# A change to a kernel

A Trainium2 kernel in raw Bass. Each change is traced through the code before it is run; then its result is given, and at the end why.

## The inputs

The reference program's inputs, by name, type and shape:

~~~text
x: float32 [8, 256, 512]
ctx_2048: float32 [8, 256, 512]
mask_BxS2_bk0: bool [8, 256]
L0_ffn_gate_w: float32 [512, 1536]
L0_ffn_up_w: float32 [512, 1536]
L0_ffn_down_w: float32 [1536, 512]
L0_ffn_gate_scale: float32 [1536]
L0_ffn_up_scale: float32 [1536]
L0_ffn_down_scale: float32 [512]
L1_xattn_Wh: float32 [4, 128, 128]
L1_xattn_wg_w: float32 [512, 512]
L1_xattn_wo_w: float32 [512, 512]
L1_xattn_gn_gamma: float32 [512]
L1_xattn_gn_beta: float32 [512]
L1_ffn_gate_w: float32 [8, 512]
L1_ffn_w1: float32 [8, 512, 704]
L1_ffn_w2: float32 [8, 352, 512]
L1_ffn_sw1: float32 [352, 512]
L1_ffn_sw2: float32 [352, 512]
L1_ffn_sw3: float32 [512, 352]
~~~

## The kernel

This version passes the check below. Parts that the changes do not touch are left out, as marked.

~~~python
import concourse.bass as bass
from concourse import mybir
from contextlib import ExitStack
def build_decoder_pair(nc, x_in, ctx_in, mask_in, l0_gate, l0_up, l0_down, l0_gscale, l0_uscale, l0_dscale,
                       wh_in, wg_in, wo_in, gamma_in, beta_in, router_in, w1_in, w2_in, sw1_in, sw2_in, sw3_in,
                       decay_in, out):
    F32, F16 = mybir.dt.float32, mybir.dt.float16
    U8, U32, I32 = mybir.dt.uint8, mybir.dt.uint32, mybir.dt.int32
    ALU, ACT, AX = mybir.AluOpType, mybir.ActivationFunctionType, mybir.AxisListType
    P = 128
    BATCH, SEQ, DIM = x_in.shape
    CTX = ctx_in.shape[1]
    ROWT = SEQ // P
    TILES = BATCH * ROWT
    TOK = BATCH * SEQ
    KC = DIM // P
    GT = 4
    GW = GT * P
    GROUPS = TILES // GT
    FFN = l0_gate.shape[1]
    FC = FFN // P
    QW = 3 * DIM
    SCALE = float(DIM) ** -0.5
# ... lines 24 to 26 left out
    EXPERTS = w1_in.shape[0]
    HID = w2_in.shape[1]
    HC = [P, P, HID - 2 * P]
    UNIT = 2 * HID + 3 * P
# ... lines 31 to 36 left out
    with ctx_stack as top:
# ... lines 38 to 44 left out
        def done(s, n):
            return n + 1 + next(free for t, free in free_at_start.values() if t is s)
        def room(s, n):
            return n + 1
        ident = sb(top, "ident", [P, P], F32)
        x_res = sb(top, "x_res", [P, TILES, DIM], F32)
        xn = sb(top, "xn", [P, GT, DIM], F32)
        stats = sb(top, "stats", [P, GT, 6], F32)
        meanvar = sb(top, "meanvar", [P, GT, 2], F32)
        vareps = sb(top, "vareps", [P, GT], F32)
        rstd = sb(top, "rstd", [P, GT], F32)
# ... lines 56 to 64 left out
        xT_hi = sb(top, "xT_hi", [P, KC, TOK], F16)
        xT_lo = sb(top, "xT_lo", [P, KC, TOK], F16)
        with ExitStack() as pairs:
            pair = [pairs.enter_context(nc.psum_tensor(f"pair{i}", [P, 2, 512], F32)) for i in range(4)]
        bank = [top.enter_context(nc.psum_tensor(f"bank{i}", [P, 512], F32)) for i in range(8)]
        ffn_w = ExitStack()
        RAW = 3
        raw = sb(ffn_w, "raw", [P, RAW, QW], F32)
        expo = sb(ffn_w, "expo", [P, QW], F32)
        wq = sb(ffn_w, "wq", [P, FC, QW], F16)
        gscale = sb(ffn_w, "gscale", [P, FC], F32)
        uscale = sb(ffn_w, "uscale", [P, FC], F32)
# ... lines 77 to 94 left out
        silu = sb(ffn, "silu", [P, 2, GW], F32)
        fused = sb(ffn, "fused", [P, 2, GW], F32)
# ... lines 97 to 108 left out
        wh_lo = sb(ret, "wh_lo", [P, HEADS, P], F16)
# ... lines 110 to 152 left out
        before = sb(moe, "before", [P, P], F16)
# ... lines 154 to 191 left out
        loads = [sem(f"loads{i}") for i in range(max(BATCH, EXPERTS))]
        batches_loaded = sem("batches_loaded")
        a_stats, a_meanvar, a_vareps, a_rstd, a_xn = (sem("a_" + n) for n in ("stats", "meanvar", "vareps", "rstd", "xn"))
# ... lines 195 to 198 left out
        a_scores, a_masked, a_probs, a_probsT_psum, a_probsT, a_readout, a_rinv, a_resid = (
            sem("a_" + n, 1) for n in ("scores", "masked", "probs", "probsT_psum", "probsT", "readout", "rinv", "resid"))
        out_stored = sem("out_stored")
        weights_loaded, c_hi, c_lo = sem("weights_loaded"), sem("c_hi"), sem("c_lo")
# ... lines 203 to 206 left out
        g_stats, g_meanvar, g_vareps, g_rstd = (sem("g_" + n) for n in ("stats", "meanvar", "vareps", "rstd"))
# ... lines 208 to 211 left out
        def norm_sems(t):
            return {n: sem(f"{t}_{n}", free) for n, free in (("stats", 0), ("meanvar", 0), ("vareps", 0), ("rstd", 0),
                                                             ("xn", 0), ("xT_psum", 1), ("hi", 0), ("lo", 1))}
        nb = norm_sems("b")
        nr = norm_sems("r")
        nd = norm_sems("d")
# ... lines 218 to 226 left out
        d_gate_ps, d_up_ps, d_silu = (sem("d_" + n) for n in ("gate_ps", "up_ps", "silu"))
# ... lines 228 to 235 left out
        y_added = sem("y_added")
        ring_loaded = [sem(f"ring_loaded{i}") for i in range(RAW)]
        scales_loaded = sem("scales_loaded")
        w_step = sem("w_step")
        w_quant = sem("w_quant", 1)
# ... lines 241 to 246 stand in the diff
            return l0_up.rearrange("(k p) f -> p k f", p=P)[:, :, i * P:(i + 1) * P]
        waits_passed = sem("waits_passed")
        def hold(engine, semaphore, value):
            engine.wait_ge(semaphore, value)
            engine.sem_inc(waits_passed, 1)
        def sw_units():
            for t in range(2):
                for k in range(KC):
                    at = slice(t * HID, (t + 1) * HID)
                    yield bank[(t * KC + k) % 4][:, 0:HID], sw_split[:, k, 0, at], sw_split[:, k, 1, at]
            for c, rows in enumerate(HC):
                at = slice(2 * HID + c * P, 2 * HID + (c + 1) * P)
                yield (bank[(2 * KC + c) % 4][0:rows, :].rearrange("r (k n) -> r k n", n=P),
                       sw_split[0:rows, :, 0, at], sw_split[0:rows, :, 1, at])
            yield (bank[(2 * KC + len(HC)) % 4][:, 0:KC * EXPERTS].rearrange("p (k e) -> p k e", e=EXPERTS),
# ... lines 262 to 264 left out
        def _(sp):
            for s, free in free_at_start.values():
                if free:
                    sp.sem_inc(s, free)
# ... lines 269 to 271 left out
            for b in range(BATCH):
                sp.dma_start(x_res[:, ROWT * b:ROWT * (b + 1), :], xv[b]).then_inc(loads[b], 16)
                sp.dma_start(ctx_nat[:, ROWT * b:ROWT * (b + 1), :], cv[b]).then_inc(loads[b], 16)
            sp.dma_start(gscale[:], l0_gscale.rearrange("(c p) -> p c", p=P),
                         allow_slow_non_contiguous=True).then_inc(scales_loaded, 16)
            sp.dma_start(uscale[:], l0_uscale.rearrange("(c p) -> p c", p=P),
                         allow_slow_non_contiguous=True).then_inc(scales_loaded, 16)
            sp.dma_start(dscale[:], l0_dscale.partition_broadcast(P)).then_inc(scales_loaded, 16)
            def load_raw(i):
                slot = i % RAW
                rv = raw[:, slot, 0:2 * DIM].rearrange("p (t k f) -> p t k f", t=2, f=P)
                sp.dma_start(rv[:, 0], gate_chunk(i)).then_inc(ring_loaded[slot], 16)
                sp.dma_start(rv[:, 1], up_chunk(i)).then_inc(ring_loaded[slot], 16)
                sp.dma_start(raw[:, slot, 2 * DIM:QW], l0_down[i * P:(i + 1) * P, :]).then_inc(ring_loaded[slot], 16)
            for i in range(RAW):
                load_raw(i)
            def store_unit(e2, u):
                slot, k = u % 2, u % KC
# ... lines 290 to 307 stand in the diff
                    slot, k = u % 2, u % KC
                    sp.wait_ge(u_lo, room(u_lo, e2 * 8 + u))
                    w1e = w1_in.rearrange("(a b) (k p) f -> p b k a f", b=2, p=P)[:, u // KC, k, e2]
                    w2e = w2_in.rearrange("(a b) i n -> b i a n", b=2)[u // KC, :, e2, k * P:(k + 1) * P]
                    sp.dma_start(unit_f32[:, slot, 0:2 * HID], w1e).then_inc(u_loaded[slot], 16)
                    sp.dma_start(unit_f32[:, slot, 2 * HID:2 * HID + 2 * P].rearrange("p (c n) -> p c n", n=P),
                                 w2e[0:2 * P].rearrange("(c p) n -> p c n", p=P)).then_inc(u_loaded[slot], 16)
                    sp.dma_start(unit_f32[0:HC[2], slot, 2 * HID + 2 * P:UNIT], w2e[2 * P:HID]).then_inc(u_loaded[slot], 16)
# ... lines 316 to 318 left out
            sp.wait_ge(b_resid, TILES)
# ... lines 320 to 335 left out
            for e in range(2):
                sp.dma_start(experts[:, EXPERTS - 1 - e, :].rearrange("p (k u) -> p k u", k=KC),
                             split_w[e].rearrange("k p u -> p k u")).then_inc(loads[e], 16)
            def load_tile(i, slot, lap):
                if lap is not None:
                    sp.wait_ge(t_xT, i - XR + 1)
                sp.dma_start(xg[:, slot, :], sorted_x[bass.ds(i * P, P), :]).then_inc(ring_loaded[slot], 16)
            def store_tile(i, slot):
                sp.wait_ge(t_ycopy, done(t_ycopy, i))
                sp.dma_start(sorted_y[bass.ds(i * P, P), :], ty[:, slot, :]).then_inc(t_y_stored[slot], 16)
# ... lines 346 to 355 left out
            ov = out.rearrange("b (j p) d -> p (b j) d", p=P)
            for t in range(TILES):
                sp.wait_ge(y_added, TOP_K * t + TOP_K)
                sp.dma_start(ov[:, t, :], x_res[:, t, :]).then_inc(out_stored, 16)
            sp.wait_ge(out_stored, 16 * TILES)
        @block.gpsimd
        def _(pool):
            pool.memset(ident[:], 0.0).then_inc(ident_zero, 1)
# ... lines 364 to 366 left out
            pool.affine_select(out=ident[:], in_=ident[:], compare_op=ALU.not_equal, fill=1.0, base=0,
                               pattern=[[-1, P]], channel_multiplier=1).then_inc(ident_ready, 1)
            pool.wait_ge(half_ready, 1)
            def inverse_deviation(n, s_meanvar, s_vareps, s_rstd, width):
                hold(pool, s_meanvar, n + 1)
                pool.tensor_scalar(vareps[:, 0:width], meanvar[:, 0:width, 1], LN_EPS, None, ALU.add).then_inc(s_vareps, 1)
                pool.wait_ge(s_vareps, n + 1)
                pool.tensor_tensor(rstd[:, 0:width], vareps[:, 0:width], minus_half[:, 0:width], ALU.pow).then_inc(s_rstd, 1)
            with pool.Fori(0, BATCH) as b:
                pool.wait_ge(batches_loaded, b + 1)
                pool.wait_ge(a_ctxT_psum, room(a_ctxT_psum, b))
                pool.tensor_copy(ctx_stage[:], ctx_nat[:, bass.ds(ROWT * b, ROWT), :]).then_inc(a_ctx_staged, 1)
# ... lines 379 to 388 stand in the diff
            with pool.Fori(0, HEADS) as h:
                pool.wait_ge(c_scores, room(c_scores, h))
                pool.tensor_copy(wh_head[:], wh_f32[:, h, :]).then_inc(c_head, 1)
            def group_deviation(t):
                pool.wait_ge(g_vareps, t + 1)
                pool.tensor_tensor(gn_rstd[:, bass.ds(t, 1)], gn_vareps[:, bass.ds(t, 1)], minus_half[:, 0:1], ALU.pow).then_inc(g_rstd, 1)
            def gamma_beta(t):
                pool.wait_ge(g_ynorm, t + 1)
                pool.tensor_tensor(y_gamma[:], y_norm[:], gamma[:], ALU.mult).then_inc(g_ygamma, 1)
                pool.wait_ge(g_z, room(g_z, t))
                hold(pool, g_ygamma, done(g_ygamma, t))
                pool.tensor_tensor(y[:], y_gamma[:], beta[:], ALU.add).then_inc(g_y, 1)
# ... lines 401 to 403 left out
            with pool.Fori(0, TILES - 2) as t:
# ... lines 405 to 407 left out
            with pool.Fori(0, GROUPS) as g:
                inverse_deviation(g, nd["meanvar"], nd["vareps"], nd["rstd"], GT)
# ... lines 410 to 422 left out
            for t in range(TILES):
                for c in range(TOP_K):
                    at = c * TILES + t
# ... lines 426 to 430 left out
            for e in range(EXPERTS):
                pool.wait_ge(loads[e], 48)
                pool.sem_inc(experts_loaded, 1)
            for i in range(XR):
                pool.wait_ge(t_y_stored[i], 16 * (SLOTS // XR + 1))
            for n in range(TOP_K * TILES):
# ... lines 437 to 439 left out
                at = c * TILES + t
# ... lines 441 to 444 left out
        def _(pe):
# ... lines 446 to 469 left out
            def transpose_probs(b):
                pe.wait_ge(a_probs, done(a_probs, b))
                pe.wait_ge(a_probsT, room(a_probsT, b))
                for m in range(CTX // P):
                    for j in range(ROWT):
                        last = pe.transpose(bank[5][:, m * SEQ + j * P:m * SEQ + (j + 1) * P],
                                            probs[:, j, m * P:(m + 1) * P], ident[:])
                last.then_inc(a_probsT_psum, 1)
            def read_out(b):
                pe.wait_ge(a_probsT, done(a_probsT, b))
                pe.wait_ge(a_resid, room(a_resid, b))
# ... lines 481 to 489 left out
            with pe.Fori(1, BATCH - 1) as b:
                score(b)
                transpose_inputs(b + 1)
                read_out(b - 1)
                transpose_probs(b)
            score(BATCH - 1)
            read_out(BATCH - 2)
            transpose_probs(BATCH - 1)
# ... lines 498 to 545 stand in the diff
                    pe.wait_ge(c_copied, room(c_copied, h * 12 + i))
                    for n, (w, part) in enumerate(((wh_hi, xT_hi), (wh_hi, xT_lo), (wh_lo, xT_hi))):
                        last = pe.matmul(bank[i][:], w[:, h, :], part[:, h, i * GW:(i + 1) * GW],
                                         start=(n == 0), stop=(n == 2))
                    last.then_inc(c_proj, 1)
                pe.wait_ge(c_head, h + 1)
                for i in range(GROUPS):
# ... lines 553 to 555 left out
                for i in range(GROUPS):
                    pe.wait_ge(c_copied, done(c_copied, h * 12 + 4 + i))
                    for j in range(GT):
                        last = pe.transpose(bank[i][:, j * P:(j + 1) * P], kT[:, (GT * i + j) * P:(GT * i + j + 1) * P], ident[:])
                    last.then_inc(c_proj, 1)
                pe.wait_ge(c_masked, room(c_masked, h))
                for b in range(BATCH):
                    pe.matmul(bank[4][:, 0:SEQ], kT[:, b * SEQ:b * SEQ + P], qT[:, b * SEQ:(b + 1) * SEQ],
                              start=(b == 0), stop=(b == BATCH - 1))
                for b in range(BATCH):
# ... lines 566 to 612 left out
            for g in range(GROUPS):
                pe.wait_ge(nd["xn"], g + 1)
                pe.wait_ge(nd["lo"], room(nd["lo"], g))
# ... lines 616 to 619 left out
                last.then_inc(nd["xT_psum"], 1)
            pe.wait_ge(nd["lo"], done(nd["lo"], GROUPS - 1))
# ... lines 622 to 692 left out
            def tile_transpose(i, slot, lap):
                pe.wait_ge(ring_loaded[slot], 16 * lap + (48 * (FC // RAW) + 16))
# ... lines 695 to 698 left out
            def tile_up(i, room_of):
                pe.wait_ge(t_xlo, done(t_xlo, i))
                pe.wait_ge(t_h, room(t_h, i))
                for k in range(KC):
                    for part, w in ((xgT_hi, 0), (xgT_hi, 1), (xgT_lo, 0)):
                        at = (2 * k + w) * UNIT
# ... lines 705 to 751 left out
        def _(act):
            def copy_inputs(b):
# ... lines 754 to 756 left out
                act.activation(xnT0[:].rearrange("p k (j c) -> p j k c", c=P), pv, ACT.Copy).then_inc(a_xnT, 1)
                act.wait_ge(a_ctxT_psum, done(a_ctxT_psum, b))
                act.activation(ctxT[:, :, bass.ds(b * CTX, CTX)].rearrange("p k (j c) -> p j k c", c=P),
                               pair[1][:].rearrange("p j (k c) -> p j k c", c=P), ACT.Copy).then_inc(a_ctxT, 1)
            def exponentials(b):
# ... lines 762 to 764 left out
                for j in range(ROWT):
                    last = act.activation(probs[:, j, :], scores_sb[:, j, :], ACT.Exp, bias=negmax[:, j:j + 1],
                                          scale=SCALE, accum_out=rowsum[:, j:j + 1])
                last.then_inc(a_probs, 1)
            def copy_probsT(b):
                act.wait_ge(a_probsT_psum, done(a_probsT_psum, b))
                act.wait_ge(a_readout, room(a_readout, b))
                act.activation(probsT[:].rearrange("p m s -> p (m s)"), bank[5][:], ACT.Copy).then_inc(a_probsT, 1)
            copy_inputs(0)
            with act.Fori(0, BATCH - 1) as b:
                copy_inputs(b + 1)
                exponentials(b)
# ... lines 777 to 816 stand in the diff
                act.activation(wgo_hi[:, i], wgo_f32[:, i], ACT.Copy, scale=WS).then_inc(c_hi, 1)
            with act.Fori(0, HEADS) as h:
                act.wait_ge(c_scores, room(c_scores, h))
                for i in range(3 * GROUPS):
                    if i == 2 * GROUPS:
                        act.wait_ge(c_o_ps, room(c_o_ps, 4 * h + 3))
                    act.wait_ge(c_proj, h * 12 + i + 1)
                    at = slice(i % GROUPS * GW, (i % GROUPS + 1) * GW)
                    dst = (qT[:, at], kT[:, at], v[:].rearrange("p t e -> p (t e)")[:, at])[i // GROUPS]
                    act.activation(dst, bank[i % GROUPS][:], ACT.Copy, scale=1.0 / WS if i < GROUPS else 1.0).then_inc(c_copied, 1)
            def relu_gate(t):
                act.wait_ge(g_w_ps, t + 1)
                act.wait_ge(g_z, room(g_z, t))
                act.activation(w_relu[:], bank[0][:], ACT.Relu, scale=1.0 / WS).then_inc(g_w, 1)
            def split_z(t):
                act.wait_ge(g_zT_ps, done(g_zT_ps, t))
                act.wait_ge(g_wo, room(g_wo, t))
                act.activation(zT_hi[:].rearrange("p k c -> p (k c)"), bank[1][:], ACT.Copy).then_inc(g_hi, 1)
            relu_gate(0)
            with act.Fori(0, TILES - 1) as t:
                relu_gate(t + 1)
# ... lines 838 to 844 stand in the diff
            act.wait_ge(d_route, 2)
            act.activation(prob[:], prob[:], ACT.Exp).then_inc(d_exp, 1)
            for m in range(GROUPS):
                for c in range(4):
                    if c < 3:
# ... lines 850 to 852 left out
                        act.activation(hg[0:rows, q % 2, :], bank[q % 2][0:rows, :], ACT.Silu, scale=1.0 / WS).then_inc(d_silu, 1)
                    if c:
# ... lines 855 to 858 left out
                        act.activation(hT_hi[0:rows, m % 2, c - 1, :], hp[0:rows, q % 2, :], ACT.Copy).then_inc(d_hhi, 1)
            act.wait_ge(d_acc, done(d_acc, TILES - 1))
            act.wait_ge(d_scattered, 16 * TOP_K * TILES)
            for e in range(2, EXPERTS):
                act.dma_start(experts[:, EXPERTS - 1 - e, :].rearrange("p (k u) -> p k u", k=KC),
                              split_w[e].rearrange("k p u -> p k u")).then_inc(loads[e], 16)
            def tile_x_hi(i):
                act.wait_ge(t_xT, i + 1)
                act.activation(xgT_hi[:].rearrange("p k c -> p (k c)"), bank[0][:], ACT.Copy).then_inc(t_xhi, 1)
            def tile_silu(i):
                act.wait_ge(t_gu, i + 1)
                act.wait_ge(t_h, room(t_h, i))
                act.activation(tg[:], bank[1][:, 0:HID], ACT.Silu, scale=1.0 / WS).then_inc(t_silu, 1)
            def tile_h_hi(i):
                act.wait_ge(t_hT, done(t_hT, i))
                act.activation(thT_hi[:].rearrange("p k c -> p (k c)"), bank[3][:, 0:3 * P], ACT.Copy).then_inc(t_hhi, 1)
            def tile_y(i, slot, lap):
                act.wait_ge(t_y, i + 1)
                act.wait_ge(t_y_stored[slot], 16 * lap + 16)
                act.activation(ty[:, slot, :], bank[4][:], ACT.Copy, scale=1.0 / WS).then_inc(t_ycopy, 1)
# ... lines 879 to 882 left out
            with act.Fori(0, SLOTS // XR - 1) as lap:
                for s in range(XR):
                    i = lap * XR + (s + 1)
                    tile_silu(i)
                    tile_x_hi(i + 1)
                    tile_y(i - 1, s, lap)
# ... lines 889 to 893 left out
                tile_y(i - 1, (i - 1) % XR, (i - 1) // XR)
                tile_h_hi(i)
            tile_y(SLOTS - 1, (SLOTS - 1) % XR, (SLOTS - 1) // XR)
        @block.vector
        def _(dve):
# ... lines 899 to 905 stand in the diff
                hold(dve, a_stats, ROWT * b + ROWT)
# ... lines 907 to 912 stand in the diff
                    last = dve.tensor_scalar(xn0[:, j, :], x_res[:, ROWT * b + j, :], meanvar[:, j, 0:1],
                                             rstd[:, j:j + 1], ALU.subtract, ALU.mult)
                last.then_inc(a_xn, 1)
            def mask_and_max(b):
                dve.wait_ge(a_scores, done(a_scores, b))
                dve.wait_ge(a_probs, room(a_probs, b))
                mb = maskbias[:, b, :]
                for j in range(ROWT):
                    last = dve.tensor_tensor(scores_sb[:, j, :], bank[4][:, j * CTX:(j + 1) * CTX], mb, ALU.add)
# ... lines 922 to 925 left out
                dve.tensor_scalar(negmax[:], rowmax[:], -SCALE, None, ALU.mult).then_inc(a_negmax, 1)
            def inverse_sums(b):
# ... lines 928 to 930 left out
                dve.tensor_scalar(rscale[:], rinv[:], valid[:, bass.ds(b, 1)], None, ALU.mult).then_inc(a_rscale, 1)
            def add_readout(b):
                dve.wait_ge(a_rscale, b + 1)
                dve.wait_ge(a_readout, done(a_readout, b))
                for j in range(ROWT):
                    t = ROWT * b + j
# ... lines 937 to 1018 stand in the diff
                dve.wait_ge(b_down, done(b_down, FC * g + FC - 1))
                for i in range(GT):
                    t = GT * g + i
# ... lines 1022 to 1041 stand in the diff
            for i in range(2):
                dve.scalar_tensor_tensor(wgo_lo[:, i], wgo_f32[:, i], WS, wgo_hi[:, i], ALU.mult, ALU.subtract).then_inc(c_lo, 1)
            oT = ctxT[:].rearrange("p h (b j e) -> p h b j e", j=ROWT, e=P)
            dve.wait_ge(filled, 3)
            with dve.Fori(0, HEADS) as h:
                dve.wait_ge(c_scores, done(c_scores, h))
                dve.tensor_tensor(scaled[:, 0:SEQ], bank[4][:, 0:SEQ], decay[:, 0, h, :], ALU.mult)
                dve.tensor_tensor(scaled[:, SEQ:], bank[5][:, 0:P], decay[:, 1, h, P:SEQ], ALU.mult).then_inc(c_masked, 1)
                dve.wait_ge(c_masked, done(c_masked, h))
                dve.wait_ge(c_o_ps, room(c_o_ps, 4 * h + 3))
                dve.tensor_scalar(floored[:], scaled[:], -1.0, 1.0, ALU.mult, ALU.max).then_inc(c_scaled, 1)
# ... lines 1053 to 1055 left out
                for j in range(ROWT):
                    for half in range(2):
                        o = 2 * j + half
                        dve.wait_ge(c_o_ps, done(c_o_ps, 4 * h + o))
                        dve.tensor_copy(oT[:, h, 4 * half:4 * half + 4, j, :],
                                        bank[6 + half][:].rearrange("p (b e) -> p b e", e=P)).then_inc(c_o_copied, 1)
            o_tile = ctxT[:].rearrange("p h (t e) -> p t h e", e=P)
            def group_stats(t):
                dve.bn_stats(gn_stats[:], o_tile[:, t]).then_inc(g_stats, 1)
                hold(dve, g_stats, t + 1)
                dve.bn_aggr(gn_meanvar[:], gn_stats[:]).then_inc(g_meanvar, 1)
                dve.wait_ge(g_meanvar, t + 1)
                dve.tensor_copy(gn_mean[:, bass.ds(t, 1)], gn_meanvar[:, 0:1])
                dve.tensor_scalar(gn_vareps[:, bass.ds(t, 1)], gn_meanvar[:, 1:2], GN_EPS, None, ALU.add).then_inc(g_vareps, 1)
            def group_normalise(t):
                dve.wait_ge(g_rstd, t + 1)
                dve.wait_ge(g_ygamma, room(g_ygamma, t))
                dve.tensor_scalar(y_norm[:].rearrange("p (h e) -> p h e", e=P), o_tile[:, t], gn_mean[:, bass.ds(t, 1)],
                                  gn_rstd[:, bass.ds(t, 1)], ALU.subtract, ALU.mult).then_inc(g_ynorm, 1)
            def gate_product(t):
# ... lines 1076 to 1078 left out
                dve.tensor_tensor(z[:], w_relu[:], y[:], ALU.mult).then_inc(g_z, 1)
            def split_z_lo(t):
                dve.wait_ge(g_hi, t + 1)
                dve.tensor_tensor(zT_lo[:].rearrange("p k c -> p (k c)"), bank[1][:], zT_hi[:].rearrange("p k c -> p (k c)"),
                                  ALU.subtract).then_inc(g_lo, 1)
            def add_output(t):
                dve.wait_ge(g_wo, done(g_wo, t))
                dve.scalar_tensor_tensor(x_res[:, t, :], bank[2][:], 1.0 / WS, x_res[:, t, :], ALU.mult, ALU.add).then_inc(g_resid, 1)
# ... lines 1087 to 1109 left out
            for g in range(GROUPS):
                for i in range(GT):
                    dve.bn_stats(stats[:, i, :], x_res[:, GT * g + i, :]).then_inc(nd["stats"], 1)
                dve.wait_ge(nd["stats"], GT * g + GT)
                for i in range(GT):
                    last = dve.bn_aggr(meanvar[:, i, :], stats[:, i, :])
                last.then_inc(nd["meanvar"], 1)
                dve.wait_ge(nd["rstd"], g + 1)
                for i in range(GT):
# ... lines 1119 to 1125 stand in the diff
            steps = [0]
            def route(instruction):
                instruction.then_inc(d_route, 1)
                steps[0] += 1
                dve.wait_ge(d_route, steps[0])
# ... lines 1131 to 1136 left out
            route(dve.tensor_scalar(rank[:], logits, 1.0 / WS, None, ALU.mult))
            dve.tensor_reduce(prob_max[:], rank[:], AX.X, ALU.max).then_inc(d_weights, 1)
            dve.wait_ge(d_weights, 1)
            route(dve.tensor_tensor(prob[:], rank[:], prob_max[:].unsqueeze(2).broadcast_to(per_tile), ALU.subtract))
            dve.wait_ge(d_exp, 1)
            route(dve.tensor_reduce(prob_sum[:], prob[:], AX.X, ALU.add))
            route(dve.reciprocal(prob_max[:], prob_sum[:]))
            route(dve.tensor_tensor(prob[:], prob[:], prob_max[:].unsqueeze(2).broadcast_to(per_tile), ALU.mult))
# ... lines 1145 to 1155 left out
            dve.tensor_tensor(expert_w[:], prob[:], prob_max[:].unsqueeze(2).broadcast_to(per_tile), ALU.mult).then_inc(d_weights, 1)
            dve.wait_ge(d_weights, 2)
            def shared_hidden(m):
                for c in range(4):
                    if c < 3:
# ... lines 1161 to 1164 left out
                        dve.scalar_tensor_tensor(hp[0:rows, q % 2, :], bank[2 + q % 2][0:rows, :], 1.0 / WS, hg[0:rows, q % 2, :],
                                                 ALU.mult, ALU.mult).then_inc(d_prod, 1)
                    if c:
                        rows, q = HC[c - 1], m * 3 + c - 1
                        dve.wait_ge(d_hhi, q + 1)
                        dve.tensor_tensor(hT_lo[0:rows, m % 2, c - 1, :], hp[0:rows, q % 2, :],
                                          hT_hi[0:rows, m % 2, c - 1, :], ALU.subtract).then_inc(d_hlo, 1)
            def shared_add(m):
                for i in range(GT):
                    t = m * GT + i
                    dve.wait_ge(d_y_ps, done(d_y_ps, m * GT + i))
                    dve.scalar_tensor_tensor(x_res[:, t, :], bank[4 + i][:], 1.0 / WS, x_res[:, t, :],
                                             ALU.mult, ALU.add).then_inc(d_acc, 1)
# ... lines 1178 to 1202 left out
            dve.tensor_scalar(tile_expert_i[:, 0], tile_expert[:], -1.0, EXPERTS - 1.0, ALU.mult, ALU.add).then_inc(d_tile_expert, 1)
            dve.tensor_scalar(tile_expert_i[:, 1], tile_expert[:], 1.0, None, ALU.add).then_inc(d_tile_expert, 1)
# ... lines 1205 to 1208 left out
            def tile_x_lo(i):
                dve.wait_ge(t_xhi, i + 1)
                dve.tensor_tensor(xgT_lo[:].rearrange("p k c -> p (k c)"), bank[0][:], xgT_hi[:].rearrange("p k c -> p (k c)"),
                                  ALU.subtract).then_inc(t_xlo, 1)
            def tile_product(i):
                dve.wait_ge(t_silu, i + 1)
                dve.wait_ge(t_hT, room(t_hT, i))
                dve.scalar_tensor_tensor(th[:, 0:HID], bank[2][:, 0:HID], 1.0 / WS, tg[:], ALU.mult, ALU.mult).then_inc(t_h, 1)
            def tile_h_lo(i):
                dve.wait_ge(t_hhi, i + 1)
                dve.tensor_tensor(thT_lo[:].rearrange("p k c -> p (k c)"), bank[3][:, 0:3 * P],
                                  thT_hi[:].rearrange("p k c -> p (k c)"), ALU.subtract).then_inc(t_hlo, 1)
# ... lines 1221 to 1242 left out
def decay_table(heads, seq, head_dim):
# ... lines 1244 to 1246 left out
    expo = idx[None, :] - idx[:, None]
# ... lines 1248 to 1269 left out
~~~

## The check

Each version is built for the chip and then run in the instruction-level simulator with its race detector on. The run must end, and the outputs must be finite and agree with the reference within bounds. A version can fail by a data race, a semaphore race, a deadlock, NaN or inf, wrong values, a read of memory that it has not written, or a refusal by the build. The simulator fills memory that was never written with NaN and refuses most reads of bytes that still belong to an earlier tile. The race detector takes semaphore waits and drains, with what follows from them, as order. Queue order serves between TensorE's matmuls and transposes, except in the row-tile case below; on another engine it does not order a compute instruction's write after an earlier compute instruction's read, whatever the distance. It also counts as data races, when nothing orders them, two engines on one PSUM bank and 32-partition quadrant, reads included; two matmuls from different row tiles of one tiling mode into one bank and quadrant; and two Pool instructions in which different Q7 cores both read or both write the same 16 partitions, the cores being counted from each operand's start partition. A wait on an engine's compute instruction covers its earlier compute instructions. Most reads of SBUF or PSUM bytes last written under another tensor's name are refused, padding included.

## Change 1, to the kernel above

~~~diff
--- before.py
+++ after.py
@@ -241,6 +241,19 @@
         b_gate_ps, b_up_ps, b_silu, b_flo, b_resid = (sem("b_" + n) for n in ("gate_ps", "up_ps", "silu", "flo", "resid"))
         b_fused, b_fhi, b_down = sem("b_fused", 2), sem("b_fhi", 2), sem("b_down", FR)
         b_scaled = sem("b_scaled", GT)
+        AFTER_B, AFTER_C = (4, 5), (8, 9)
+        def ffn_items(g, b_rows, c_rows):
+            n = 0 if isinstance(g, int) and g == 0 else g * (FC + 4) - 2
+            i = 0
+            for c in range(FC):
+                yield "chunk", c, n, i % 2
+                n, i = n + 1, i + 1
+                if b_rows and c in AFTER_B:
+                    yield "b", AFTER_B.index(c), n, i % 2
+                    n, i = n + 1, i + 1
+                if c_rows and c in AFTER_C:
+                    yield "c", AFTER_C.index(c), n, i % 2
+                    n, i = n + 1, i + 1
         def gate_chunk(i):
             return l0_gate.rearrange("(k p) f -> p k f", p=P)[:, :, i * P:(i + 1) * P]
         def up_chunk(i):
@@ -290,18 +303,20 @@
                 sp.wait_ge(u_lo, done(u_lo, e2 * 8 + u))
                 dst = split_w.rearrange("(a b) k p u -> b k p a u", b=2)[u // KC, k, :, e2]
                 sp.dma_start(dst, unit_split[:, slot].rearrange("p s u -> p (s u)")).then_inc(u_stored[slot], 16)
+            for b in range(BATCH):
+                sp.wait_ge(loads[b], 32)
+                sp.sem_inc(batches_loaded, 1)
+            for slot in range(RAW):
+                sp.wait_ge(ring_loaded[slot], 48)
+                sp.sem_inc(batches_loaded, 1)
+            for i in range(RAW, FC):
+                sp.wait_ge(w_quant, done(w_quant, i - RAW))
+                load_raw(i)
             sp.wait_ge(filled, 1)
             for i in range(3):
                 n = SLOTS // 3
                 sp.dma_start(sorted_x[i * n * P:(i + 1) * n * P, :].rearrange("(a p) d -> p a d", p=P),
                              zeros[:].unsqueeze(1).broadcast_to([P, n, DIM])).then_inc(d_filled, 16)
-            for b in range(BATCH):
-                sp.wait_ge(loads[b], 32)
-                sp.sem_inc(batches_loaded, 1)
-            for i in range(RAW, FC):
-                sp.wait_ge(w_quant, done(w_quant, i - RAW))
-                load_raw(i)
-            ov = out.rearrange("b (j p) d -> p (b j) d", p=P)
             sp.wait_ge(filled, 2)
             with sp.Fori(0, EXPERTS * KC // 8) as e2:
                 for u in range(8):
@@ -379,10 +394,15 @@
                 inverse_deviation(b, a_meanvar, a_vareps, a_rstd, ROWT)
             pool.wait_ge(a_resid, done(a_resid, BATCH - 1))
             pool.memset(unit_f32[:], 0.0).then_inc(filled, 1)
-            with pool.Fori(0, GROUPS) as g:
-                inverse_deviation(g, nb["meanvar"], nb["vareps"], nb["rstd"], GT)
-            with pool.Fori(0, GROUPS) as g:
-                inverse_deviation(g, nr["meanvar"], nr["vareps"], nr["rstd"], GT)
+            def group_inverse(g, s):
+                inverse_deviation(g, s["meanvar"], s["vareps"], s["rstd"], GT)
+            group_inverse(0, nb)
+            group_inverse(1, nb)
+            with pool.Fori(1, GROUPS - 1) as g:
+                group_inverse(g + 1, nb)
+                group_inverse(g - 1, nr)
+            group_inverse(GROUPS - 2, nr)
+            group_inverse(GROUPS - 1, nr)
             pool.wait_ge(b_resid, TILES)
             pool.memset(weightT[:], 1.0).then_inc(filled, 1)
             pool.wait_ge(weights_loaded, 96)
@@ -498,48 +518,61 @@
             read_out(BATCH - 1)
             def transpose_group(g, s):
                 pe.wait_ge(s["xn"], g + 1)
-                pe.wait_ge(s["lo"], room(s["lo"], g))
                 for i in range(GT):
                     for k in range(KC):
                         last = pe.transpose(pair[i // 2][:, i % 2, k * P:(k + 1) * P], xn[:, i, k * P:(k + 1) * P], ident[:])
                 last.then_inc(s["xT_psum"], 1)
-            with pe.Fori(0, GROUPS) as g:
-                transpose_group(g, nb)
-            def gate_up(g, c):
-                n = g * FC + c
+            transpose_group(0, nb)
+            def gate_up(g, c, n, slot):
                 pe.wait_ge(w_quant, done(w_quant, c))
                 pe.wait_ge(b_fused, room(b_fused, n))
-                for t, (at, signal) in enumerate(((c % 2, b_gate_ps), (2 + c % 2, b_up_ps))):
+                for t, (at, signal) in enumerate(((slot, b_gate_ps), (2 + slot, b_up_ps))):
                     for k in range(KC):
                         for part in (xT_hi, xT_lo):
                             last = pe.matmul(bank[at][:], wq[:, c, (t * KC + k) * P:(t * KC + k + 1) * P],
                                              part[:, k, bass.ds(g * GW, GW)],
                                              start=(k == 0 and part is xT_hi), stop=(k == KC - 1 and part is xT_lo))
                     last.then_inc(signal, 1)
+            def transpose_half(g, half, s, n, slot):
+                pe.wait_ge(s["xn"], g + 1)
+                pe.wait_ge(b_fused, room(b_fused, n))
+                for at, i, signal in ((slot, 2 * half, b_gate_ps), (2 + slot, 2 * half + 1, b_up_ps)):
+                    for k in range(KC):
+                        last = pe.transpose(bank[at][:, k * P:(k + 1) * P], xn[:, i, k * P:(k + 1) * P], ident[:])
+                    last.then_inc(signal, 1)
             def down_chunk(g, c):
                 n = g * FC + c
                 pe.wait_ge(b_fhi, done(b_fhi, n))
                 pe.wait_ge(b_flo, n + 1)
-                if c == 0:
-                    pe.wait_ge(b_scaled, room(b_scaled, GT * g + GT - 1))
                 for i in range(GT):
+                    if c == 0:
+                        pe.wait_ge(b_scaled, room(b_scaled, GT * g + i))
                     for part in (fT_hi, fT_lo):
                         last = pe.matmul(bank[4 + i][:], part[:, c % FR, i * P:(i + 1) * P],
                                          wq[:, c, 2 * DIM:QW], start=(c == 0 and part is fT_hi),
                                          stop=(c == FC - 1 and part is fT_lo))
                 last.then_inc(b_down, 1)
-            pe.wait_ge(nb["lo"], done(nb["lo"], GROUPS - 1))
-            with pe.Fori(0, GROUPS) as g:
-                for c in range(FC):
-                    gate_up(g, c)
-                    if c:
-                        down_chunk(g, c - 1)
-                down_chunk(g, FC - 1)
+            def ffn_group(g, b_rows=True, c_rows=True):
+                for kind, c, n, slot in ffn_items(g, b_rows, c_rows):
+                    if kind == "b":
+                        transpose_half(g + 1, c, nb, n, slot)
+                    elif kind == "c":
+                        transpose_half(g - 1, c, nr, n, slot)
+                    else:
+                        gate_up(g, c, n, slot)
+                        if c:
+                            down_chunk(g, c - 1)
+                        elif c_rows:
+                            down_chunk(g - 1, FC - 1)
+            pe.wait_ge(nb["lo"], done(nb["lo"], 0))
+            ffn_group(0, c_rows=False)
+            with pe.Fori(1, GROUPS - 1) as g:
+                ffn_group(g)
+            ffn_group(GROUPS - 1, b_rows=False)
+            down_chunk(GROUPS - 1, FC - 1)
+            transpose_group(GROUPS - 1, nr)
             pe.wait_ge(b_scaled, done(b_scaled, TILES - 1))
-            with pe.Fori(0, GROUPS) as g:
-                transpose_group(g, nr)
-            pe.wait_ge(nr["lo"], done(nr["lo"], GROUPS - 1))
-            pe.wait_ge(c_lo, 3)
+            pe.wait_ge(nr["lo"], done(nr["lo"], 0))
             pe.wait_ge(filled, 3)
             with pe.Fori(0, HEADS) as h:
                 for i in range(GROUPS):
@@ -777,40 +810,52 @@
                 copy_probsT(b)
             exponentials(BATCH - 1)
             copy_probsT(BATCH - 1)
-            def split_hi(g, s):
-                act.wait_ge(s["xT_psum"], done(s["xT_psum"], g))
+            def split_hi(g, s, n=0):
+                act.wait_ge(s["xT_psum"], done(s["xT_psum"], n))
                 for h in range(2):
-                    last = act.activation(xT_hi[:, :, bass.ds((GT * g + 2 * h) * P, 2 * P)].rearrange("p k (j c) -> p j k c", c=P),
+                    act.activation(xT_hi[:, :, bass.ds((GT * g + 2 * h) * P, 2 * P)].rearrange("p k (j c) -> p j k c", c=P),
                                    pair[h][:].rearrange("p j (k c) -> p j k c", c=P),
-                                   ACT.Copy)
-                last.then_inc(s["hi"], 1)
-            with act.Fori(0, GROUPS) as g:
-                split_hi(g, nb)
+                                   ACT.Copy).then_inc(s["hi"], 1)
+            split_hi(0, nb)
             act.wait_ge(scales_loaded, 48)
             def unit_hi(n, slot, lap):
                 act.wait_ge(u_loaded[slot], 48 * lap + 48)
                 act.wait_ge(u_stored[slot], 16 * lap + 16)
                 act.activation(unit_split[:, slot, 0, :], unit_f32[:, slot, :], ACT.Copy, scale=WS).then_inc(u_hi, 1)
-            def gate(g, c):
-                n = g * FC + c
+            def gate(c, n, slot):
                 act.wait_ge(b_gate_ps, n + 1)
                 act.wait_ge(b_fused, room(b_fused, n))
-                act.activation(silu[:, c % 2, :], bank[c % 2][:], ACT.Silu, scale=gscale[:, c:c + 1]).then_inc(b_silu, 1)
-            def fused_hi(g, c):
-                n = g * FC + c
+                act.activation(silu[:, slot, :], bank[slot][:], ACT.Silu, scale=gscale[:, c:c + 1]).then_inc(b_silu, 1)
+            def half_hi(g, half, n, slot):
+                act.wait_ge(b_up_ps, n + 1)
+                act.wait_ge(b_fused, room(b_fused, n))
+                for at, i in ((slot, 2 * half), (2 + slot, 2 * half + 1)):
+                    last = act.activation(xT_hi[:, :, bass.ds((GT * g + i) * P, P)],
+                                          bank[at][:].rearrange("p (k c) -> p k c", c=P), ACT.Copy)
+                last.then_inc(b_silu, 1)
+            def fused_hi(g, c, n):
                 act.wait_ge(b_fused, done(b_fused, n))
-                act.wait_ge(b_down, room(b_down, n))
+                act.wait_ge(b_down, room(b_down, g * FC + c))
                 act.activation(fT_hi[:, c % FR, :], fused[:, c % 2, :], ACT.Copy).then_inc(b_fhi, 1)
-            with act.Fori(0, GROUPS) as g:
-                for c in range(FC):
-                    gate(g, c)
-                    if c:
-                        fused_hi(g, c - 1)
-                    if c < EXPERTS * KC // GROUPS:
-                        unit_hi(g * (EXPERTS * KC // GROUPS) + c, c % 2, g * (EXPERTS * KC // GROUPS // 2) + c // 2)
-                fused_hi(g, FC - 1)
-            with act.Fori(0, GROUPS) as g:
-                split_hi(g, nr)
+            def ffn_group(g, b_rows=True, c_rows=True, units=12):
+                for kind, c, n, slot in ffn_items(g, b_rows, c_rows):
+                    if kind == "b":
+                        half_hi(g + 1, c, n, slot)
+                    elif kind == "c":
+                        half_hi(g - 1, c, n, slot)
+                    else:
+                        if c:
+                            fused_hi(g, c - 1, last_chunk)
+                        gate(c, n, slot)
+                        last_chunk = n
+                        if c < units:
+                            unit_hi((g - 1) * FC + c, c % 2, (g - 1) * (FC // 2) + c // 2)
+                fused_hi(g, FC - 1, last_chunk)
+            ffn_group(0, c_rows=False, units=0)
+            with act.Fori(1, GROUPS - 1) as g:
+                ffn_group(g)
+            ffn_group(GROUPS - 1, b_rows=False, units=EXPERTS * KC - (GROUPS - 2) * FC)
+            split_hi(GROUPS - 1, nr)
             act.wait_ge(weights_loaded, 96)
             act.activation(wh_hi[:], wh_f32[:], ACT.Copy, scale=WS).then_inc(c_hi, 1)
             for i in range(2):
@@ -838,7 +883,7 @@
                 split_z(t)
             split_z(TILES - 1)
             with act.Fori(0, GROUPS) as g:
-                split_hi(g, nd)
+                split_hi(g, nd, g)
             for n, (src, hi, lo) in enumerate(sw_units()):
                 act.wait_ge(d_sw_ps, n + 1)
                 act.activation(hi, src, ACT.Copy, scale=WS).then_inc(d_sw_hi, 1)
@@ -899,7 +944,7 @@
             dve.wait_ge(mask_loaded, 16)
             dve.tensor_scalar(maskbias[:], mask_u8[:], -MASKED, MASKED, ALU.mult, ALU.add).then_inc(a_bias, 1)
             dve.tensor_reduce(valid[:], mask_u8[:], AX.X, ALU.max).then_inc(a_valid, 1)
-            def normalise0(b):
+            def normalise0(b, quantised=None):
                 dve.wait_ge(batches_loaded, b + 1)
                 for j in range(ROWT):
                     dve.bn_stats(stats[:, j, :], x_res[:, ROWT * b + j, :]).then_inc(a_stats, 1)
@@ -907,6 +952,8 @@
                 for j in range(ROWT):
                     last = dve.bn_aggr(meanvar[:, j, :], stats[:, j, :])
                 last.then_inc(a_meanvar, 1)
+                if quantised:
+                    quantise_start(*quantised)
                 dve.wait_ge(a_rstd, b + 1)
                 dve.wait_ge(a_xnT_psum, room(a_xnT_psum, b))
                 for j in range(ROWT):
@@ -937,82 +984,95 @@
                     last = dve.scalar_tensor_tensor(x_res[:, t, :], bank[6 + j][:], rscale[:, j:j + 1], x_res[:, t, :],
                                                     ALU.mult, ALU.add)
                 last.then_inc(a_resid, 1)
+            def quantise_start(i, chunk, part):
+                dve.wait_ge(w_quant, room(w_quant, i))
+                dve.tensor_scalar(expo[:].bitcast(U32), part.bitcast(U32), 0x7F800000, None,
+                                  ALU.bitwise_and).then_inc(w_step, 1)
+                dve.wait_ge(w_step, i * 3 + 1)
+                dve.tensor_scalar(expo[:], expo[:], 2.0 ** -6, 1.5 * 2.0 ** 20, ALU.max, ALU.mult).then_inc(w_step, 1)
+            def quantise_end(i, chunk, part):
+                dve.wait_ge(w_step, i * 3 + 2)
+                dve.tensor_tensor(part, part, expo[:], ALU.add).then_inc(w_step, 1)
+                dve.wait_ge(w_step, i * 3 + 3)
+                dve.tensor_tensor(chunk, part, expo[:], ALU.subtract).then_inc(w_quant, 1)
+            def chunk_of(i):
+                dve.wait_ge(ring_loaded[i % RAW], 48 * (i // RAW) + 48)
+                return i, wq[:, i, :], raw[:, i % RAW, :]
             dve.wait_ge(a_bias, 1)
             dve.wait_ge(a_valid, 1)
             normalise0(0)
             normalise0(1)
             mask_and_max(0)
             normalise0(2)
-            with dve.Fori(1, BATCH - 2) as b:
+            def batch_steps(b, quantised=None):
                 inverse_sums(b - 1)
                 mask_and_max(b)
-                normalise0(b + 2)
+                normalise0(b + 2, quantised)
                 add_readout(b - 1)
+                if quantised:
+                    quantise_end(*quantised)
+            batch_steps(1)
+            with dve.Fori(0, RAW) as i:
+                hold(dve, batches_loaded, i + (BATCH + 1))
+                batch_steps(i + 2, (i, wq[:, i, :], raw[:, i, :]))
+            batch_steps(RAW + 2, chunk_of(RAW))
             inverse_sums(BATCH - 3)
             mask_and_max(BATCH - 2)
             add_readout(BATCH - 3)
+            chunk = chunk_of(RAW + 1)
+            quantise_start(*chunk)
+            quantise_end(*chunk)
             inverse_sums(BATCH - 2)
             mask_and_max(BATCH - 1)
             add_readout(BATCH - 2)
             inverse_sums(BATCH - 1)
             add_readout(BATCH - 1)
-            def quantise(i, slot, lap):
-                dve.wait_ge(ring_loaded[slot], 48 * lap + 48)
-                dve.wait_ge(w_quant, room(w_quant, i))
-                dve.tensor_scalar(expo[:].bitcast(U32), raw[:, slot, :].bitcast(U32), 0x7F800000, None,
-                                  ALU.bitwise_and).then_inc(w_step, 1)
-                dve.wait_ge(w_step, i * 3 + 1)
-                dve.tensor_scalar(expo[:], expo[:], 2.0 ** -6, 1.5 * 2.0 ** 20, ALU.max, ALU.mult).then_inc(w_step, 1)
-                dve.wait_ge(w_step, i * 3 + 2)
-                dve.tensor_tensor(raw[:, slot, :], raw[:, slot, :], expo[:], ALU.add).then_inc(w_step, 1)
-                dve.wait_ge(w_step, i * 3 + 3)
-                dve.tensor_tensor(wq[:, i, :], raw[:, slot, :], expo[:], ALU.subtract).then_inc(w_quant, 1)
-            with dve.Fori(0, FC // RAW) as lap:
-                for slot in range(RAW):
-                    quantise(lap * RAW + slot, slot, lap)
-            def normalise(g, s):
-                if s is nb:
-                    dve.wait_ge(a_resid, done(a_resid, BATCH - 1))
+            def group_stats(g, s):
                 for i in range(GT):
                     dve.bn_stats(stats[:, i, :], x_res[:, GT * g + i, :]).then_inc(s["stats"], 1)
                 hold(dve, s["stats"], GT * g + GT)
                 for i in range(GT):
                     last = dve.bn_aggr(meanvar[:, i, :], stats[:, i, :])
                 last.then_inc(s["meanvar"], 1)
+            def group_rows(g, s):
                 dve.wait_ge(s["rstd"], g + 1)
-                dve.wait_ge(s["xT_psum"], room(s["xT_psum"], g))
                 for i in range(GT):
                     last = dve.tensor_scalar(xn[:, i, :], x_res[:, GT * g + i, :], meanvar[:, i, 0:1],
                                              rstd[:, i:i + 1], ALU.subtract, ALU.mult)
                 last.then_inc(s["xn"], 1)
-            def split_lo(g, s):
-                dve.wait_ge(s["hi"], g + 1)
+            def split_lo(g, s, n=0):
                 for i in range(GT):
                     at = bass.ds((GT * g + i) * P, P)
+                    if i % 2 == 0:
+                        dve.wait_ge(s["hi"], 2 * n + i // 2 + 1)
                     last = dve.tensor_tensor(xT_lo[:, :, at], pair[i // 2][:, i % 2, :].rearrange("p (k c) -> p k c", c=P),
                                              xT_hi[:, :, at], ALU.subtract)
                 last.then_inc(s["lo"], 1)
-            normalise(0, nb)
-            with dve.Fori(0, GROUPS - 1) as g:
-                split_lo(g, nb)
-                normalise(g + 1, nb)
-            split_lo(GROUPS - 1, nb)
+            dve.wait_ge(a_resid, done(a_resid, BATCH - 1))
+            group_stats(0, nb)
+            group_rows(0, nb)
+            split_lo(0, nb)
             dve.wait_ge(scales_loaded, 48)
             dve.wait_ge(filled, 2)
             def unit_lo(n, slot):
                 dve.wait_ge(u_hi, n + 1)
                 dve.scalar_tensor_tensor(unit_split[:, slot, 1, :], unit_f32[:, slot, :], WS, unit_split[:, slot, 0, :],
                                          ALU.mult, ALU.subtract).then_inc(u_lo, 1)
-            def product(g, c):
-                n = g * FC + c
+            def half_lo(g, half, n, slot):
+                dve.wait_ge(b_silu, n + 1)
+                for at, i in ((slot, 2 * half), (2 + slot, 2 * half + 1)):
+                    cols = bass.ds((GT * g + i) * P, P)
+                    last = dve.tensor_tensor(xT_lo[:, :, cols], bank[at][:].rearrange("p (k c) -> p k c", c=P),
+                                             xT_hi[:, :, cols], ALU.subtract)
+                last.then_inc(b_fused, 1)
+            def product(g, c, n, slot):
                 dve.wait_ge(b_silu, n + 1)
                 dve.wait_ge(b_up_ps, n + 1)
-                dve.wait_ge(b_fhi, room(b_fhi, n))
-                dve.scalar_tensor_tensor(fused[:, c % 2, :], bank[2 + c % 2][:], uscale[:, c:c + 1], silu[:, c % 2, :],
+                dve.wait_ge(b_fhi, room(b_fhi, g * FC + c))
+                dve.scalar_tensor_tensor(fused[:, c % 2, :], bank[2 + slot][:], uscale[:, c:c + 1], silu[:, slot, :],
                                          ALU.mult, ALU.mult).then_inc(b_fused, 1)
             def fused_lo(g, c):
-                n = g * FC + c
-                dve.wait_ge(b_fhi, done(b_fhi, n))
+                dve.wait_ge(b_fhi, done(b_fhi, g * FC + c))
                 dve.tensor_tensor(fT_lo[:, c % FR, :], fused[:, c % 2, :], fT_hi[:, c % FR, :],
                                   ALU.subtract).then_inc(b_flo, 1)
             def add_down(g):
@@ -1022,20 +1082,42 @@
                     dve.tensor_tensor(down[:, i % 2, :], bank[4 + i][:], dscale[:], ALU.mult).then_inc(b_scaled, 1)
                     dve.wait_ge(b_scaled, done(b_scaled, GT * g + i))
                     dve.tensor_tensor(x_res[:, t, :], x_res[:, t, :], down[:, i % 2, :], ALU.add).then_inc(b_resid, 1)
-            with dve.Fori(0, GROUPS) as g:
-                for c in range(FC):
-                    product(g, c)
-                    if c:
-                        fused_lo(g, c - 1)
-                    if c < EXPERTS * KC // GROUPS:
-                        unit_lo(g * (EXPERTS * KC // GROUPS) + c, c % 2)
-                fused_lo(g, FC - 1)
-                add_down(g)
+            def ffn_group(g, b_rows=True, c_rows=True, units=12, quantised=0):
+                for kind, c, n, slot in ffn_items(g, b_rows, c_rows):
+                    if kind == "b":
+                        half_lo(g + 1, c, n, slot)
+                        continue
+                    if kind == "c":
+                        half_lo(g - 1, c, n, slot)
+                        continue
+                    product(g, c, n, slot)
+                    if c < units:
+                        unit_lo((g - 1) * FC + c, c % 2)
+                    if c < quantised:
+                        chunk = chunk_of(FC - quantised + c)
+                        quantise_start(*chunk)
+                    fused_lo(g, c)
+                    if c < quantised:
+                        quantise_end(*chunk)
+                    if c_rows and c == 0:
+                        add_down(g - 1)
+                    if b_rows and c == AFTER_B[0] - 3:
+                        group_stats(g + 1, nb)
+                    if b_rows and c == AFTER_B[0] - 2:
+                        group_rows(g + 1, nb)
+                    if c_rows and c == AFTER_C[0] - 3:
+                        hold(dve, b_resid, GT * g)
+                        group_stats(g - 1, nr)
+                    if c_rows and c == AFTER_C[0] - 2:
+                        group_rows(g - 1, nr)
+            ffn_group(0, c_rows=False, units=0, quantised=FC - RAW - 2)
+            with dve.Fori(1, GROUPS - 1) as g:
+                ffn_group(g)
+            ffn_group(GROUPS - 1, b_rows=False, units=EXPERTS * KC - (GROUPS - 2) * FC)
+            add_down(GROUPS - 1)
             dve.wait_ge(b_resid, TILES)
-            normalise(0, nr)
-            with dve.Fori(0, GROUPS - 1) as g:
-                split_lo(g, nr)
-                normalise(g + 1, nr)
+            group_stats(GROUPS - 1, nr)
+            group_rows(GROUPS - 1, nr)
             split_lo(GROUPS - 1, nr)
             dve.wait_ge(c_hi, 3)
             dve.scalar_tensor_tensor(wh_lo[:], wh_f32[:], WS, wh_hi[:], ALU.mult, ALU.subtract).then_inc(c_lo, 1)
@@ -1119,7 +1201,7 @@
                     last = dve.tensor_scalar(xn_all[:, GT * g + i, :], x_res[:, GT * g + i, :], meanvar[:, i, 0:1],
                                              rstd[:, i:i + 1], ALU.subtract, ALU.mult)
                 last.then_inc(nd["xn"], 1)
-                split_lo(g, nd)
+                split_lo(g, nd, g)
             for n, (src, hi, lo) in enumerate(sw_units()):
                 dve.wait_ge(d_sw_hi, n + 1)
                 dve.scalar_tensor_tensor(lo, src, WS, hi, ALU.mult, ALU.subtract).then_inc(d_sw_lo, 1)
~~~

### Trace

1. The diff, hunk by hunk.
   - Names: adds `AFTER_B`, `AFTER_C` and `ffn_items`, which numbers bank slots through a group.
   - SP: the batch counting moves ahead of the zero fills, `batches_loaded` gains RAW counts for the ring slots, and one of the two `ov` lines goes.
   - Pool: the nb and nr inverse deviations are interleaved.
   - PE: row transposes of groups g+1 and g-1 go into the banks of the FFN loop. The waits on `s["lo"]` and `c_lo` before them or before the heads are altered or removed.
   - ACT: `split_hi` counts `hi` once per half. `half_hi` is new, and the unit splits move to groups 1 and up.
   - Nd calls: pass an explicit n.
   - DVE: quantisation enters the attention loop and group 0. `half_lo`, `group_rows` and the delayed `add_down` are new.

2. Does the numbering of `ffn_items` agree across engines? The passing unit arithmetic and AFTER_C suggest FC = 12. Group 0 starts at n = 0 and has 12 + 2 = 14 items. Group 1 starts at 1*16 - 2 = 14 and has 16 items, and group 2 starts at 30. Every count is even, so `i % 2` alternates across group ends. `b_fused` starts with 2 free, so item n waits for item n-2 on the same slot. All three engines use the same generator. The numbers agree.

3. Is a bank read while it is refilled? Item n writes banks `slot` and `2 + slot` after `room(b_fused, n)`. The increment of item n-2 comes from DVE `product` or `half_lo`, each of which waits for `b_silu`, so ACT's read is also finished. `half_hi` waits for `b_up_ps`, which covers the earlier gate transposes on PE. Closed by `dve.wait_ge(b_silu, n + 1)`.

4. `fused_hi(g, c - 1, last_chunk)` waits for `done(b_fused, last_chunk)`. After a "b" or "c" item, `last_chunk` still names the previous chunk's n, because it is set only in the chunk branch. For c = 5 it is chunk 4's n. `fused_hi` precedes `gate`, and DVE product c-1 needs only gate c-1, so no cycle is formed.

5. Xn and xT reuse. `group_rows(g + 1, nb)` runs at c = 2, and PE transposes after chunks 4 and 5. `group_rows(g - 1, nr)` runs at c = 6, after the DVE has passed product 6. Product 6 waits for `b_up_ps` of an item later than both "b" items, so PE has read `xn`. For the next group, product 2 follows both "c" items. `half_hi(g - 1, ...)` overwrites columns that PE finished in group g-1, and the later `b_up_ps` covers those matmuls.

6. Banks 4 to 7. `down_chunk(g, 0)` now waits per tile on `room(b_scaled, GT * g + i)`, and `b_scaled` starts with GT free. For g = 1, i = 0 this is 5, which tile 0's scaling supplies after 4 free. The DVE runs `add_down(g - 1)` at c = 0, after `fused_lo(g, 0)`. PE issues `down_chunk(g - 1, FC - 1)` at c = 0 as well, before needing the scaling. No cycle.

7. The attention loop: `batch_steps(1)`, then i = 0..2 as batches 2..4, then RAW + 2 = 5, so BATCH is 8. `hold(dve, batches_loaded, i + (BATCH + 1))` asks for 9, 10 and 11, and SP's sequential counts give 8 + 3. Ring reloads start after w_quant 0. Chunks 3 and 4 follow, then group 0 takes FC - 5 = 7, namely 5..11. The count is complete.

8. `transpose_group(0, nb)` rewrites banks 0 to 3 that attention used. Its `xn` wait comes after `a_resid` on the DVE, which follows the attention copies and reads. The last `transpose_group(GROUPS - 1, nr)` follows `down_chunk(GROUPS - 1, FC - 1)`, whose `b_flo` wait covers every product on the DVE. Both close.

9. Which waits left before the heads on PE? The old lines were `pe.wait_ge(nr["lo"], done(nr["lo"], GROUPS - 1))`, `pe.wait_ge(c_lo, 3)` and `pe.wait_ge(filled, 3)`. Now the `nr["lo"]` wait with 0 and `filled` remain. The single nr `split_lo` increments `lo` once, so the first is right. What does `c_lo` guard? The DVE writes `wh_lo[:]` with `.then_inc(c_lo, 1)` and `wgo_lo[:, i]` twice more, all after `split_lo(GROUPS - 1, nr)` and after `dve.wait_ge(c_hi, 3)`. ACT writes `wh_hi` with `then_inc(c_hi, 1)`.

10. Does another wait stand before PE's first read? The first trip of the head loop is `pe.wait_ge(c_copied, room(c_copied, h * 12 + i))`, value 1 at h = 0, i = 0. ACT's own copies of `c_copied` wait for `c_proj`, which only PE raises, so value 1 must come from SP's starting free count. The matmuls with `wh_hi`, `wh_hi` and `wh_lo` follow at once. `c_head` is waited only after this projection loop, and comes from Pool in any case.

11. Could `filled` carry the order? Pool increments it for `weightT` after `b_resid` reaches TILES, before its `weights_loaded` wait. It observes neither `c_hi` nor `c_lo`. Could `nr["lo"]`? The DVE raises it before the `wh_lo` write, and the `hi` behind it is raised by ACT before `wh_hi`. A wait on an instruction covers only earlier ones, and both writes are later.

12. So PE's read of `wh_hi` is unordered with ACT's write, and its read of `wh_lo` with the DVE's write. The Trainium skill's architecture page says the engines run in parallel and synchronise only through semaphores. PE queue order gives nothing against other engines. In time, the `wh_lo` read may even precede its write, which would meet unwritten or foreign bytes. ACT's short `wh_hi` copy comes right after `split_hi`, while the DVE still has its last two `split_lo` operations, so `wh_hi` is probably already written when matmul 0 reads it unordered.

13. Weighing: the numbering, bank reuse and ring hold. The removed `c_lo` wait leaves the projection weights unordered on every schedule. A race on `wh_hi` or `wh_lo` at the first head is the expected report. A refused read of unwritten `wh_lo` is the second possibility, depending on timing.

Verdict before the run: it fails with a data race (chance of passing: 4 in 100).

### Result

The version read memory that it had not written, or went out of bounds.

~~~text
RuntimeError: Attempt to read data for sbuf tensor wh_lo (id: 51) accessed memory that's potentially conflicting with
  - raw (line 39, 
~~~

## Trying a fix

Steps 9 to 12 found it: `wh_lo` (id: 51) is read by PE before the DVE writes it, while the bytes still belong to `raw`. The cut message attaches "line 39" to `raw`. The lost `pe.wait_ge(c_lo, 3)` must return; through `c_hi` it also covers `wh_hi`.

~~~diff
--- before.py
+++ after.py
@@ -574,4 +574,5 @@
             pe.wait_ge(b_scaled, done(b_scaled, TILES - 1))
             pe.wait_ge(nr["lo"], done(nr["lo"], 0))
+            pe.wait_ge(c_lo, 3)
             pe.wait_ge(filled, 3)
             with pe.Fori(0, HEADS) as h:
~~~

The DVE raises `c_lo` three times, each after `dve.wait_ge(c_hi, 3)`, so the wait orders every high and low projection weight before the first head. Neither ACT nor the DVE needs a head matmul to reach those writes, so no cycle arises. The remaining risk is a second fault in the heads or later, or a race that the refused read hid; the numbering and bank reuse in the trace appear sound. Chance of passing: 88 in 100.

The patched version passed the check.

The run confirms that `pe.wait_ge(c_lo, 3)`, placed again before the head loop, cures the fault; the patched version was not run on a chip. Counting to 3 also takes in the two `wgo_lo` parts, as before the change. PE gives up starting the first head's `wh_hi` matmuls while the DVE still splits weights. The rest of the change stays. It passed only as a whole, so no single hunk is proven alone.

## Why change 1 failed

The rule that decides the case comes from the check: most reads of SBUF or PSUM bytes last written under another tensor's name are refused, as this read of `wh_lo` was. Before the change, `pe.wait_ge(c_lo, 3)` protected these lines. A chip would be harmed: the Trainium skill's architecture overview says engines synchronise only through semaphores, so PE could multiply stale `raw` data.

The trace in hindsight. Steps 9 to 12 hold: they found the missing wait and named the possible read of unwritten `wh_lo`. The weak step is 13, which ranked "A race on `wh_hi` or `wh_lo`" first and left the refused read as a possibility "depending on timing", so the verdict named the wrong kind of failure.

Step 4 says that product c-1 needs only gate c-1. The code also makes `product` wait for `b_up_ps` and for room in `b_fhi`. PE's `gate_up` and the `fused_hi` of an earlier chunk supply those, so its conclusion of no cycle stands.

Step 12 says that the `wh_hi` copy comes right after `split_hi`. It passes over `act.wait_ge(weights_loaded, 96)`, which stands between them. The loads that raise this semaphore are in left-out lines, so its estimate that `wh_hi` was probably already written rests on lines not shown.

Step 12 estimated only when `wh_hi` lands; the delay of `wh_lo` was never estimated. The printed code gives it: `dve.wait_ge(c_hi, 3)` puts three ACT copies, one of them the whole of `wh_hi`, ahead of the DVE operation that writes `wh_lo`. PE has only two matmuls between its waits and the `wh_lo` read. The first head would therefore most likely read it before any write, and the check refuses such a read where it occurs.

The `wh_hi` race of step 12 is real by the code but was not reported. The patched version does not have it, since `c_lo` at 3 implies `c_hi` at 3.

To carry over. When a change drops a semaphore wait before the first read of a buffer placed over older memory, compare the work before that read with the work before the write. If the write hangs on a longer chain across engines, forecast a refused read before a reported race.
